# A change to a kernel

A Trainium2 kernel in raw Bass. Each change is traced through the code before it is run; then its result is given, and at the end why.

## The inputs

From the reference program:

~~~python
kernel_name = 'mk_hybrid_d1_jaxref_r8_f778f1'
~~~

The reference program's inputs, by name, type and shape:

~~~text
L0_attn_a_x: float32 [1, 1024, 256]
L0_attn_a_Win: float32 [12320, 256]
L0_attn_a_Wout: float32 [256, 2048]
L0_attn_a_A_log: float32 [32]
L0_attn_a_dt_bias: float32 [32]
L0_attn_a_conv_w_x: float32 [32, 64, 4]
L0_attn_a_conv_w_b: float32 [32, 128, 4]
L0_attn_a_conv_w_c: float32 [32, 128, 4]
L0_attn_b_in_proj_w: float32 [256, 1344]
L0_attn_b_conv_w: float32 [768, 4]
L0_attn_b_conv_b: float32 [768]
L0_attn_b_A_log: float32 [64]
L0_attn_b_D: float32 [64]
L0_attn_b_dt_bias: float32 [64]
L0_attn_b_norm_w: float32 [512]
L0_attn_b_out_proj_w: float32 [512, 256]
L0_ffn_wa: float32 [256, 16]
L0_ffn_rg: float32 [16, 256, 128]
L0_ffn_rgb: float32 [16, 128]
L0_ffn_rw1: float32 [16, 256, 128]
L0_ffn_rb1: float32 [16, 128]
L0_ffn_rw2: float32 [16, 128, 256]
L0_ffn_rb2: float32 [16, 256]
L0_ffn_sg: float32 [2, 256, 128]
L0_ffn_sgb: float32 [2, 128]
L0_ffn_sw1: float32 [2, 256, 128]
L0_ffn_sb1: float32 [2, 128]
L0_ffn_sw2: float32 [2, 128, 256]
L0_ffn_sb2: float32 [2, 256]
~~~

## The kernel

This version passes the check below. Parts that the changes do not touch are left out, as marked.

~~~python
from contextlib import ExitStack
import numpy as np
import concourse.bass as bass
from concourse import mybir
from concourse.alu_op_type import AluOpType as ALU
ACT = mybir.ActivationFunctionType
F32 = mybir.dt.float32
F32R = mybir.dt.float32r
AX_X = mybir.AxisListType.X
P = 128
T, D = 1024, 256
NC = T // P
KD = D // P
TAPS = 4
NS = 128
BANK = 512
HA, PA = 32, 64
PAIRS = HA * PA // P
GROUP = 2
HB, PB = 64, 8
WB = HB * PB
XT = WB // P
QUAD = 32
SUBS = QUAD // PB
E, F, SH = 16, 128, 2
EXPERTS = E + SH
# ... lines 27 to 31 left out
class Mark:
    def __init__(self, sem, value):
        self.sem, self.value = sem, value
class Lane:
    def __init__(self, engine, sem):
        self.engine, self.sem, self.count, self.reached = engine, sem, 0, {}
    def wait(self, *marks):
        for m in flat(marks):
            if m.value > self.reached.get(m.sem.name, 0):
                self.engine.wait_ge(m.sem, m.value)
                self.reached[m.sem.name] = m.value
    def do(self, build, *after, mark=True):
        self.wait(*after)
        instruction = build(self.engine)
        if mark:
            instruction.then_inc(self.sem, 1)
            self.count += 1
        return self.last()
    def last(self):
        return Mark(self.sem, self.count)
    def then(self, build, *after):
        return self.do(build, self.last(), *after)
    def copy(self, stream, dst, src, *after):
        self.wait(*after)
        self.engine.dma_start(dst, src).then_inc(stream.sem, 16)
        stream.count += 16
        return Mark(stream.sem, stream.count)
# ... lines 59 to 63 left out
class Stream:
    def __init__(self, sem):
        self.sem, self.count = sem, 0
class Ring:
    def __init__(self, buffers):
        self.buffers, self.users, self.n = buffers, [[] for _ in buffers], 0
    def take(self):
        i = self.n % len(self.buffers)
        self.n += 1
        before, self.users[i] = self.users[i], []
        return self.buffers[i], before, self.users[i]
def spread(ap, n):
    return ap.unsqueeze(len(ap.shape)).to_broadcast([*ap.shape, n])
def hybrid_block(nc, io):
    with ExitStack() as ctx:
        def sb(name, shape, dtype=F32):
            return ctx.enter_context(nc.sbuf_tensor(name, shape, dtype))
        def sem(name):
            return ctx.enter_context(nc.semaphore(name))
        PE, AC, DV, PO, SP = (Lane(engine, sem(f"{name}_done")) for name, engine in (
# ... lines 84 to 86 left out
        vT = sb("vT", [P, 2, KD, T], F32R)
# ... lines 88 to 96 left out
        bcast = [sb(f"bcast{i}", [P, T])[:, :] for i in range(4)]
# ... lines 98 to 100 left out
        narrow = sb("narrow", [P, 2, KD, HB], F32R)
        arena = sb("arena", [P, ARENA])
        psum = ctx.enter_context(nc.psum_tensor("psum", [P, 8 * BANK], F32))
        wide = Ring([psum[:, 2 * i * BANK:(2 * i + 2) * BANK] for i in range(2)])
        work = Ring([psum[:, i * BANK:(i + 1) * BANK] for i in range(4, 8)])
        scratch_a = nc.dram_tensor("scratch_a", [HA, T], F32).ap()
        scratch_b = nc.dram_tensor("scratch_b", [HB, T], F32).ap()
        scratch_e = [nc.dram_tensor(f"scratch_e{i}", [E, T], F32).ap() for i in range(2)]
        streams = {}
        def stream(name):
            if name not in streams:
                streams[name] = Stream(sem(f"dma_{name}"))
            return streams[name]
        bcast_ring = Ring(list(range(len(bcast))))
        def load_rows(row, *after):
# ... lines 116 to 123 stand in the diff
        m_ident = SP.copy(stream("ident"), ident[:, :], io["ident"])
        m_tri = SP.copy(stream("tri"), tri[:, :], io["tri"])
# ... lines 126 to 132 stand in the diff
                    c = late
                    m = DV.do(lambda e: e.bn_stats(bn6[:, c, :], x[:, c, :]), m_in[c], before)
                    m = DV.do(lambda e: e.bn_aggr(bn2[:, c, :], bn6[:, c, :]), m)
# ... lines 136 to 146 stand in the diff
                    o = bank[:, ((c % 2) * KD + k) * P:((c % 2) * KD + k + 1) * P]
                    m = PE.do(lambda e: e.transpose(o, v[:, c, k * P:(k + 1) * P], ident[:, :]), m_v, m_ident, free)
                if c % 2 == 1:
                    src = bank.rearrange("p (c k t) -> p k c t", c=2, k=KD)
                    hi, lo = (vT[:, i, :, (c - 1) * P:(c + 1) * P].rearrange("p k (c t) -> p k c t", c=2) for i in range(2))
                    m_hi = AC.do(lambda e: e.copy(hi, src), m, before)
                    m = DV.do(lambda e: e.tensor_tensor(lo, src, hi.bitcast(F32), ALU.subtract), m_hi, before)
                    users.append(m)
                    done.append(m)
            return [m_v], done
        def softplus(raw, n, dst, tmp, m):
            pos, e_, u, l = (tmp[i][:, 0:n] for i in range(4))
# ... lines 159 to 171 stand in the diff
            return DV.do(lambda e: e.tensor_tensor(lo, w, hi.bitcast(F32), ALU.subtract), m)
        PRODUCTS = ((0, 0), (1, 0), (0, 1))
        def project_narrow(width, m_w, m_vT):
            i_rows, rows_free, rows_users = bcast_ring.take()
            rows = bcast[i_rows][0:width, :]
            for half in range(2):
                bank, free, users = work.take()
                for n, (k, (i, j)) in enumerate((k, p) for k in range(KD) for p in PRODUCTS):
                    m = PE.do(lambda e: e.matmul(bank[0:width, :], narrow[:, i, k, 0:width],
                                                 vT[:, j, k, half * BANK:(half + 1) * BANK],
                                                 start=(n == 0), stop=(n == 3 * KD - 1)),
                              of_half(m_vT, half), m_w, free, mark=(n == 3 * KD - 1))
                m = AC.do(lambda e: e.copy(rows[:, half * BANK:(half + 1) * BANK], bank[0:width, :]), m, rows_free)
                users.append(m)
            bank, free, users = work.take()
            for c in range(NC):
                m_t = PE.do(lambda e: e.transpose(bank[:, c * width:(c + 1) * width], rows[:, c * P:(c + 1) * P],
                                                  ident[0:width, 0:width]), m, m_ident, free)
            rows_users.append(m_t)
# ... lines 191 to 208 stand in the diff
            m = DV.then(lambda e: e.tensor_tensor(f["lo"], a, f["hi"], ALU.subtract))
            for lhs, m_lhs, src, dst in ((tri, m_tri, "hi", "cumhi"), (tri, m_tri, "lo", "cumlo"),
                                         (ones, m_ones, "hi", "tothi"), (ones, m_ones, "lo", "totlo")):
                bank, free, users = work.take()
                mp = PE.do(lambda e, lhs=lhs, src=src, bank=bank: e.matmul(bank[:, 0:n], lhs[:, :], f[src],
# ... lines 214 to 219 stand in the diff
                        mp = PE.do(lambda e, q=q, bank=bank: e.transpose(
                            bank[:, q * P:(q + 1) * P], f["cumhi"][:, q * P:(q + 1) * P], ident[:, :]), m_c, m_ident, free)
# ... lines 222 to 231 stand in the diff
                DV.then(lambda e: e.tensor_tensor(f["skip"].rearrange("p (h c) -> p h c", c=NC),
                                                  f["t3"].rearrange("p (h c) -> p h c", c=NC), spread(skip, NC),
                                                  ALU.mult), m, m_skip)
# ... lines 235 to 246 stand in the diff
                m = AC.do(lambda e: e.activation(tile_out[:, hs], bank[:, hs], ACT.Identity, scale=w[:, TAPS - 1:TAPS],
                                                 bias=0.0 if bias is None else bias), m_pe[half], m_w, free)
            if spare is not None:
                term, term_free, term_users = spare.take()
                far = TAPS - 1
                m = m_term = AC.do(lambda e: e.activation(term[:, far:T], bank[:, 0:T - far], ACT.Identity, scale=w[:, 0:1], bias=0.0),
                               m_pe, term_free)
            late_silu()
            for s in range(1, TAPS if spare is None else TAPS - 1):
                yield
                m = DV.do(lambda e, s=s: e.scalar_tensor_tensor(
                    out=tile_out[:, s:T], in0=bank[:, 0:T - s], scalar=w[:, TAPS - 1 - s:TAPS - s],
                    in1=tile_out[:, s:T], op0=ALU.mult, op1=ALU.add), m, m_w)
            users.append(m)
            if spare is not None:
                m = PO.do(lambda e: e.tensor_tensor(tile_out[:, far:T], tile_out[:, far:T], term[:, far:T], ALU.add),
                          m, m_term)
                term_users.append(m)
            yield
            silus.append((tile_out, m, marks))
        silus = []
        def late_silu():
            for tile_out, m, marks in silus:
                marks.append(AC.do(lambda e: e.activation(tile_out, tile_out, ACT.Silu), m))
            silus.clear()
        split_ring = Ring([split[:, i] for i in range(SPLITS)])
        def split_tile(raw, m_raw):
            w, free, users = split_ring.take()
            m = AC.do(lambda e: e.copy(w[:, 0], raw), m_raw, free)
            m = PO.do(lambda e: e.tensor_tensor(w[:, 1], raw, w[:, 0].bitcast(F32), ALU.subtract), m, free)
# ... lines 277 to 295 left out
        A = Arena()
        TILES = 6
        CONV = TILES - 1
        w_ring = Ring([A(KD * TILES * P).rearrange("p (k i m) -> p k i m", k=KD, i=TILES) for _ in range(2)])
# ... lines 300 to 302 left out
        wdt = A(KD * HA).rearrange("p (k h) -> p k h", k=KD)
        dtb, alog = A(HA), A(HA)
        raw_a = A(HA * NC)
        small_a = A(13 * HA * NC).rearrange("p (i n) -> p i n", i=13)
        u_ring = Ring([(A(T).rearrange("p (c m) -> p c m", c=NC), A(T).rearrange("p (c m) -> p c m", c=NC))])
        bt_ring = Ring([A(T) for _ in range(2)])
        st_ring = Ring([A(NC * PA).rearrange("p (c m) -> p c m", c=NC) for _ in range(2)])
        y_ring = Ring([A(T).rearrange("p (c m) -> p c m", c=NC) for _ in range(2)])
        y2 = v[:, 0:NC // 2, :].rearrange("p c d -> p (c d)")
        term_ring = Ring([v[:, NC // 2:NC, :].rearrange("p c d -> p (c d)")])
        LIGHT = (1, 3)
        elo2 = A(HA * NC)
        gated = Ring([A(GROUP * T).rearrange("p (g t) -> p g t", g=GROUP) for _ in range(2)])
        wout_ring = Ring([A(GROUP * D).rearrange("p (g d) -> p g d", g=GROUP) for _ in range(2)])
        nrm = [A(2 * NC) for _ in range(2)]
        m_cw = SP.copy(stream("cw"), cw, io["conv_a"])
        m_wdt = SP.copy(stream("wdt"), wdt, io["wdt_a"])
        m_dtb = SP.copy(stream("dtb"), dtb, io["dtb_a"].to_broadcast([P, HA]))
        m_alog = SP.copy(stream("alog"), alog, io["alog_a"].to_broadcast([P, HA]))
        wq = {}
        def load_pair(j):
            w, before, users = w_ring.take()
            wq[j] = (w, SP.copy(stream(f"wa{j % 2}"), w, io["w_a"][j], before), users)
        load_pair(0)
        load_pair(1)
        m_zero = [PO.do(lambda e, b=b: e.memset(b[:, 0, :], 0.0)) for b in st_ring.buffers]
        _, m_vT = layer_norm(m_x, None)
        def project_dt(wdt, m_wdt, H, bias, m_bias, raw):
            m = split_narrow(wdt, m_wdt, H)
            bank, m, users = project_narrow(H, m, m_vT)
            m = DV.do(lambda e: e.tensor_tensor(raw.rearrange("p (h c) -> p h c", c=NC),
                                                bank[:, 0:H * NC].rearrange("p (c h) -> p h c", c=NC),
# ... lines 335 to 344 stand in the diff
        split_a = {}
        def split_weights(j, i):
            for n in range(len(split_a), min(j * TILES + i + SPLITS - 1, PAIRS * TILES)):
                jj, ii = n // TILES, n % TILES
                w, m_w, users = wq[jj]
# ... lines 350 to 355 left out
        def project_pair(j):
            out, free, users = cv_ring.take()
            zt, z_free, z_users = z_ring.take()
            marks = []
            conv_out[j] = (out, marks, users)
            for i in range(CONV):
                bank, m, b_users = project(*split_weights(j, i), m_vT)
                yield from conv(out[:, i, :], bank, m, cw[:, j, i, :], m_cw, free, b_users, marks,
                                spare=term_ring if i in LIGHT else None)
                yield
            bank, m, b_users = project(*split_weights(j, CONV), m_vT)
            yield
            m = AC.do(lambda e: e.activation(zt, bank, ACT.Silu), m, z_free)
            b_users.append(m)
            z_out[j] = (zt, m, z_users)
            late_silu()
            yield
# ... lines 373 to 379 stand in the diff
            m = PO.do(lambda e: e.tensor_tensor(r3, r3, spread(fac("cumhi", h), P), ALU.subtract), m, m_fa)
            m = PO.do(lambda e: e.affine_select(out=r3, in_=r3, compare_op=ALU.is_ge, fill=MASKED, base=0,
                                                pattern=[[0, NC], [1, P]], channel_multiplier=-1), m)
            rows[h] = (buf, m, users)
        def decay_pair(j):
            for h in (2 * j, 2 * j + 1):
                buf, m, users = rows[h]
                rows[h] = (buf, AC.do(lambda e: e.activation(buf, buf, ACT.Exp), m), users)
        def unit(columns, n, after, evacuate):
            bank, free, users = work.take()
            for i in range(n):
                m = PE.do(columns(bank, i), after, free, mark=(i == n - 1))
# ... lines 392 to 398 left out
        def scan_pair(j):
            out, m_cv, cv_users = conv_out.pop(j)
            (U, Ud), u_free, u_users = u_ring.take()
            m_u = []
            def scale_u(q):
# ... lines 404 to 406 left out
                def factor(name):
                    f = fa[name][:, 2 * j * NC:(2 * j + 2) * NC].rearrange("p (g c) -> p c g", g=2)
                    return spread(f[:, cs, :], PA)
# ... lines 410 to 424 left out
            def mix(g, q):
                s = head[g]
                buf, m_e, _ = rows[2 * j + g]
# ... lines 428 to 459 left out
            def outputs(g):
# ... lines 461 to 463 left out
                buf, _, e_users = rows.pop(2 * j + g)
# ... lines 465 to 524 left out
            m = PO.do(lambda e: e.tensor_tensor(nrm[1], nrm[1], fa["elo"][:, pr], ALU.mult), m)
# ... lines 526 to 530 left out
        y2_users, nrm_users = [], []
        m_xa = [None] * (NC // 2)
        def finish_pair(j):
# ... lines 534 to 537 left out
            if j % GROUP == 0:
                gt, g_free, g_users = gated.take()
                wo, w_free, w_users = wout_ring.take()
                m_wo = SP.copy(stream(f"wo{j // GROUP % 2}"), wo, io["wout_a"][j // GROUP], w_free)
                group.update(gt=gt, free=g_free, users=g_users, wo=wo, m_wo=m_wo, w_users=w_users, m=[])
            gt = group["gt"]
            for q in range(2):
                ts = slice(q * BANK, (q + 1) * BANK)
                m = unit(transposes(lambda i: y[:, 4 * q + i, :]), 4, [m_y, m_ident],
                         lambda bank, m: DV.do(lambda e: e.tensor_tensor(gt[:, j % GROUP, ts], bank, zt[:, ts], ALU.mult),
                                               m, m_z, group["free"]))
                group["m"].append(m)
                yield
            y_users.append(PE.last())
            z_users.append(m)
            if j % GROUP == GROUP - 1:
                full.extend((dict(group), q) for q in range(NC // 2))
        full = []
        def project_out(n):
            for _ in range(min(n, len(full))):
# ... lines 558 to 564 left out
                m_xa[q] = unit(products, 2 * GROUP, [g_["m"], g_["m_wo"]],
                               lambda bank, m: DV.do(lambda e: e.tensor_tensor(
                                   xs, bank.rearrange("p (c d) -> p c d", c=2), xs, ALU.add), m, m_xa[q]))
                if q == NC // 2 - 1:
                    g_["users"].append(PE.last())
# ... lines 570 to 575 stand in the diff
            while any(live):
                rate = [done[0] / n_first if live[0] else 9e9, done[1] / n_second if live[1] else 9e9]
                i = 0 if rate[0] <= rate[1] else 1
                if next(live[i], live) is live:
                    live[i] = None
                done[i] += 1
        def pair_steps(j):
            if j + 1 < PAIRS:
                load_decays(j + 1)
            for n, _ in enumerate(scan_pair(j)):
                if n in (10, 15) and j + 1 < PAIRS:
                    exponents_head(2 * (j + 1) + (n == 15))
# ... lines 588 to 599 stand in the diff
        for _ in finish_pair(PAIRS - 1):
            pass
# ... lines 602 to 609 stand in the diff
            wa = G(KD * E).rearrange("p (k e) -> p k e", k=KD)
            gb, ub = G(EXPERTS), G(EXPERTS)
            aff, key, one, comb, c2 = (G(NC * E).rearrange("p (e c) -> p e c", c=NC) for _ in range(5))
            m1, m2, km, den = (G(NC) for _ in range(4))
            combT = G(T)
            b2w = G(D)
            gate_ring = Ring([G(BANK) for _ in range(3)])
            hid_ring = Ring([G(BANK) for _ in range(2)])
            hid2_ring = Ring([split_hid[:, i] for i in range(2)])
            down_ring = Ring([split_down[:, i] for i in range(3)])
            BIAS_AT = 8
            wq = {}
            order = list(range(E, EXPERTS)) + list(range(E))
            def load_expert(p):
                i = order[p]
# ... lines 625 to 639 stand in the diff
            hidden, rowsof = {}, {}
            split_e, split_d = [], {}
            def split_up(i):
                p = order.index(i)
                while len(split_e) < min(p + 2, EXPERTS):
                    (wg, wu, wd), m_w, users = wq[order[len(split_e)]]
                    split_e.append((split_tile(wg, m_w), split_tile(wu, m_w)))
                    w2, free, users2 = down_ring.take()
                    m = AC.do(lambda e: e.copy(w2[:, 0], wd), m_w, free)
                    m = PO.do(lambda e: e.tensor_tensor(w2[:, 1], wd, w2[:, 0].bitcast(F32), ALU.subtract), m, free)
                    users.append(m)
                    split_d[order[len(split_e) - 1]] = (w2, m, users2)
                return split_e[p]
            def up_half(i, half):
                (bg, bu), free, users = up.take()
                for bank, (w, m_w, w_users) in zip((bg, bu), split_up(i)):
                    m = product(bank, w, half, m_w, m_vT, free)
# ... lines 657 to 660 left out
                m_g = AC.do(lambda e: e.activation(gate, bg, ACT.Gelu, bias=gb[:, i:i + 1]), m, m_gb, g_free)
                if i < E:
                    rb, m_rb, rb_users = rowsof[i]
                    m_g = PO.do(lambda e: e.tensor_tensor(gate, gate, rb[:, half * BANK:(half + 1) * BANK], ALU.mult),
                                m_g, m_rb)
                    rb_users.append(m_g)
                m = DV.do(lambda e: e.scalar_tensor_tensor(out=hid, in0=bu, scalar=ub[:, i:i + 1], in1=gate,
                                                           op0=ALU.add, op1=ALU.mult), m, m_g, m_ub, h_free)
# ... lines 669 to 698 left out
            def first_best(src, best, onehot):
                DV.then(lambda e: e.tensor_reduce(best, by_chunk(src), AX_X, ALU.max))
                DV.then(lambda e: e.tensor_tensor(key, src, over_e(best), ALU.is_equal))
                DV.then(lambda e: e.tensor_tensor(by_chunk(key), by_chunk(key),
                                                  revidx[:, :].unsqueeze(1).to_broadcast([P, NC, E]), ALU.mult), m_rev)
                DV.then(lambda e: e.tensor_reduce(km, by_chunk(key), AX_X, ALU.max))
                DV.then(lambda e: e.tensor_tensor(onehot, key, over_e(km), ALU.is_equal))
            routed = {}
            def router():
                bank, m, users = project_narrow(E, m_narrow, m_vT)
                m = AC.do(lambda e: e.activation(aff, bank[:, 0:NC * E].rearrange("p (c e) -> p e c", c=NC), ACT.Exp,
                                                 scale=-1.0), m)
                users.append(m)
                yield
                DV.do(lambda e: e.tensor_scalar(aff, aff, 1.0, None, ALU.add), m)
                DV.then(lambda e: e.reciprocal(aff, aff))
                first_best(aff, m1, one)
                DV.then(lambda e: e.tensor_tensor(comb, one, over_e(m1), ALU.mult))
                DV.then(lambda e: e.scalar_tensor_tensor(out=aff, in0=one, scalar=-4.0, in1=aff,
                                                         op0=ALU.mult, op1=ALU.add))
                yield
                first_best(aff, m2, one)
                DV.then(lambda e: e.tensor_tensor(c2, one, over_e(m2), ALU.mult))
                DV.then(lambda e: e.tensor_tensor(comb, comb, c2, ALU.add))
                DV.then(lambda e: e.tensor_tensor(den, m1, m2, ALU.add))
                DV.then(lambda e: e.reciprocal(den, den))
                m = DV.then(lambda e: e.tensor_tensor(comb, comb, over_e(den), ALU.mult))
                (bank, _), free, users = up.take()
                m = PE.do(lambda e: e.transpose(bank[:, 0:P], comb.rearrange("p e c -> p (e c)"), ident[:, :]), m, free)
                m = DV.do(lambda e: e.tensor_copy(c2.rearrange("p e c -> p (e c)"), bank[:, 0:P]), m)
                users.append(m)
                routed["scr"] = SP.copy(stream("scratch"), scratch_e[n].rearrange("e (c t) -> (e c) t", c=NC),
# ... lines 731 to 740 stand in the diff
                for nxt in order[SH:s // 2 + 3] if "scr" in routed else ():
                    if nxt not in rowsof:
                        rowsof[nxt] = load_rows(scratch_e[n][nxt:nxt + 1, :], routed["scr"])
                up_half(i, half)
                if s == BIAS_AT:
                    for c in range(NC):
                        PE.do(lambda e, c=c: e.matmul(out_cols(c), combT[0:EXPERTS, c * P:(c + 1) * P],
                                                      b2w[0:EXPERTS, :], start=False, stop=False,
                                                      skip_group_check=True), routed["rows"], m_b2)
# ... lines 750 to 753 left out
                if s >= 3 and s % 2 == 1 and s // 2 + 3 < len(order):
                    load_expert(s // 2 + 3)
            m_res = PO.do(lambda e: e.tensor_tensor(x[:, :, :], x[:, :, :], v[:, :, :], ALU.add), m_v)
            m_last = [down_half(*s) for s in steps[-2:]]
            m_out = []
            for q in range(4):
                m = DV.do(lambda e, q=q: e.tensor_tensor(
# ... lines 761 to 770 stand in the diff
        wdt = B(KD * HB).rearrange("p (k h) -> p k h", k=KD)
# ... lines 772 to 783 stand in the diff
        ssq, rms = B(NC), B(NC)
        small_b = B(13 * HB * NC).rearrange("p (i n) -> p i n", i=13)
        raw_b = y.rearrange("p c m -> p (c m)")[:, 0:HB * NC]
        m_cw = SP.copy(stream("cw"), cw, io["conv_b"])
        m_cb = SP.copy(stream("cb"), cb, io["convbias_b"])
        m_nw = SP.copy(stream("nw"), nw, io["norm_b"])
        m_wdt = SP.copy(stream("wdt"), wdt, io["wdt_b"])
        m_dtb = SP.copy(stream("dtb"), dtb, io["dtb_b"].to_broadcast([P, HB]))
        m_alog = SP.copy(stream("alog"), alog, io["alog_b"].to_broadcast([P, HB]))
# ... lines 793 to 799 stand in the diff
                w, before, users = w_ring.take()
                m_w = SP.copy(stream(f"wb{n % 3}"), w, io["w_b"][n], before)
                split_b.append(split_tile(w, m_w))
                users.append(split_b[-1][1])
# ... lines 804 to 810 stand in the diff
            for _ in conv(dst, bank, m, cw[:, i, :], [m_cw, m_cb], None, users, m_cv, bias=cb[:, i:i + 1]):
                pass
        late_silu()
        m_z = []
        for q in range(XT):
            bank, m, users = project_b(6 + q)
            m = AC.do(lambda e, q=q, bank=bank: e.activation(zc[:, q, :], bank, ACT.Silu, scale=0.25), m)
# ... lines 818 to 820 left out
        for q in range(2):
            bank, free, users = work.take()
            for c in range(4 * q, 4 * q + 4):
                m = PE.do(lambda e, c=c, bank=bank: e.transpose(bank[:, (c % 4) * P:(c % 4 + 1) * P],
                                                                Bt[:, c * P:(c + 1) * P], ident[:, :]), m_cv[0], free)
            m = AC.do(lambda e, q=q, bank=bank: e.copy(Bs[:, q * BANK:(q + 1) * BANK], bank), m)
# ... lines 827 to 829 left out
            for c in range(4 * q, 4 * q + 4):
                m = PE.do(lambda e, c=c, bank=bank: e.matmul(bank[:, (c % 4) * P:(c % 4 + 1) * P],
                                                             Bt[:, c * P:(c + 1) * P], Ct[:, c * P:(c + 1) * P],
                                                             start=True, stop=True), m_cv[0:2], free)
            m = AC.do(lambda e, q=q, bank=bank: e.copy(G[:, q * BANK:(q + 1) * BANK], bank), m)
            users.append(m)
            m_g.append(m)
        g3 = G.rearrange("p (c t) -> p c t", t=P)
        m_g = PO.do(lambda e: e.affine_select(out=g3, in_=g3, compare_op=ALU.is_ge, fill=0.0, base=0,
# ... lines 839 to 854 left out
            m = DV.do(lambda e, c=c, bank=bank: e.tensor_tensor(heads(y[:, c, :]), heads(bank), per_head("skip", c),
                                                                ALU.mult), m_t, m_fb)
# ... lines 857 to 862 left out
        for c in range(NC - 1):
# ... lines 864 to 883 left out
            part, p_free, p_users = part_ring.take()
# ... lines 885 to 896 left out
        rows = {}
# ... lines 898 to 934 left out
        def finish_tile(i, pair, m, users):
# ... lines 936 to 944 left out
            for q in range(NC // 4):
                cs = slice(4 * q, 4 * q + 4)
                for c in range(4 * q, 4 * q + 4):
                    elo = fb["elo"].rearrange("p (h c) -> p h c", c=NC)[:, 16 * i:16 * (i + 1), c]
                    m = PO.do(lambda e: e.tensor_tensor(heads(y[:, c, ws]), heads(y[:, c, ws]), spread(elo, PB), ALU.mult), m_t)
            m_yb.append(m)
        late = None
        for n, h in enumerate(by_turn):
            i, s, j = n // 16, n // 4 % SUBS, n % 4
# ... lines 954 to 957 left out
            if n + AHEAD < HB:
                load_head(by_turn[n + AHEAD])
            if n + 3 < HB:
                exponents(by_turn[n + 3])
            if n + 2 < HB:
                decay_head(by_turn[n + 2])
            buf, m, users = rows.pop(h)
            m = DV.do(lambda e: e.tensor_tensor(buf, buf, G, ALU.mult), m, m_g)
            batch.append((buf, m, users))
            if j == 3:
                for c in range(NC):
                    for jj, (buf, m, _) in enumerate(batch):
                        m = PE.do(lambda e: e.matmul(pair[jj * QUAD:(jj + 1) * QUAD, c * P:(c + 1) * P],
                                                     u_padded[:, c, jj, s, :], chunk(buf, c), start=(s == 0 and c % 4 == 0),
                                                     stop=(s == SUBS - 1), skip_group_check=True),
                                  m, m_up, free, mark=(c == NC - 1 and jj == 3))
                for _, _, users in batch:
                    users.append(m)
                batch = []
            if n % 16 == 6 and late is not None:
                finish_tile(*late)
                late = None
# ... lines 980 to 985 stand in the diff
        del bcast_ring.buffers[4:], bcast_ring.users[4:]
        m_sq = []
        for c in range(NC):
            m = AC.do(lambda e, c=c: e.activation(U[:, c, :], y[:, c, :], ACT.Square, accum_out=ssq[:, c:c + 1]),
                      m_yb, PE.last())
        m = PO.do(lambda e: e.tensor_scalar(rms, ssq, 1.0 / WB, None, ALU.mult), m)
        m = PO.do(lambda e: e.tensor_scalar(rms, rms, 1e-5, None, ALU.add), m)
        m_rms = PO.do(lambda e: e.tensor_tensor(rms, rms, neghalf[:, 0:NC], ALU.pow), m)
        m_gt = []
        m_x2 = []
        for q in range(2):
            for i in range(XT):
                bank, free, users = work.take()
                for c in range(4 * q, 4 * q + 4):
                    m = PE.do(lambda e, c=c, i=i, bank=bank: e.transpose(bank[:, (c % 4) * P:(c % 4 + 1) * P],
# ... lines 1001 to 1003 left out
                m = DV.do(lambda e, i=i, ts=ts, bank=bank: e.scalar_tensor_tensor(
                    out=xt[:, i, ts], in0=bank, scalar=nw[:, i:i + 1], in1=zc[:, i, ts], op0=ALU.mult, op1=ALU.mult),
                    m, m_z, m_nw, m_rows_free)
                users.append(m)
                m_gt.append(m)
            for c2 in (4 * q, 4 * q + 2):
                bank, free, users = work.take()
                for c in (c2, c2 + 1):
                    for i in range(XT):
                        m = PE.do(lambda e, c=c, i=i, bank=bank: e.matmul(
                            bank[:, (c % 2) * D:(c % 2 + 1) * D], xt[:, i, c * P:(c + 1) * P], wout[:, i, :],
                            start=(i == 0), stop=(i == XT - 1)), m_gt, m_wout, free)
                for c in (c2, c2 + 1):
                    m_c = DV.do(lambda e, c=c, bank=bank: e.scalar_tensor_tensor(
                        out=x[:, c, :], in0=bank[:, (c % 2) * D:(c % 2 + 1) * D], scalar=rms[:, c:c + 1],
# ... lines 1019 to 1026 stand in the diff
    import concourse.bacc as bacc
    from concourse.bass_utils import run_bass_kernel_spmd
    a = {n: np.ascontiguousarray(np.asarray(t)) for n, t in inputs.items()}
    def k_major(w):
        return w.reshape(KD, P, -1).transpose(1, 0, 2)
    win = a["L0_attn_a_Win"]
    wx, wz = win[:HA * PA], win[HA * PA:2 * HA * PA]
    wb, wc = (win[2 * HA * PA + i * HA * NS:2 * HA * PA + (i + 1) * HA * NS].reshape(PAIRS, 2, NS, D) for i in range(2))
# ... lines 1035 to 1040 left out
    order = [wib[:, 2 * WB:2 * WB + NS], wib[:, 2 * WB + NS:2 * WB + 2 * NS]]
    order += [wib[:, WB + i * P:WB + (i + 1) * P] for i in range(XT)] + [wib[:, i * P:(i + 1) * P] for i in range(XT)]
    cwb, cbb = a["L0_attn_b_conv_w"], a["L0_attn_b_conv_b"]
    tiles_b = [slice(WB, WB + NS), slice(WB + NS, WB + 2 * NS)] + [slice(i * P, (i + 1) * P) for i in range(XT)]
    f = {n: a[f"L0_ffn_{n}"] for n in ("wa", "rg", "rgb", "rw1", "rb1", "rw2", "rb2", "sg", "sgb", "sw1", "sb1",
                                       "sw2", "sb2")}
    def up(routed, shared):
        return np.concatenate([routed, shared]).reshape(EXPERTS, KD, P, F).transpose(0, 2, 1, 3)
    arrays = {
        "x": a["L0_attn_a_x"].reshape(T, D),
        "w_a": w_a,
        "wdt_a": k_major(win[-HA:].T),
        "conv_a": conv_a,
        "dtb_a": a["L0_attn_a_dt_bias"].reshape(1, HA),
        "alog_a": a["L0_attn_a_A_log"].reshape(1, HA),
# ... lines 1056 to 1078 left out
    io = {n: nc.dram_tensor(f"in_{n}", t.shape, F32, kind="ExternalInput").ap() for n, t in arrays.items()}
    io["out"] = nc.dram_tensor("out", (T, D), F32, kind="ExternalOutput").ap()
# ... lines 1081 to 1083 left out
~~~

## The check

Each version is built for the chip and then run in the instruction-level simulator with its race detector on. The run must end, and the outputs must be finite and agree with the reference within bounds. A version can fail by a data race, a semaphore race, a deadlock, NaN or inf, wrong values, a read of memory that it has not written, or a refusal by the build. The simulator fills memory that was never written with NaN and refuses most reads of bytes that still belong to an earlier tile.

## Change 1, to the kernel above

~~~diff
--- before.py
+++ after.py
@@ -116,8 +116,9 @@
             i, before, users = bcast_ring.take()
             m = SP.copy(stream(f"bcast{i}"), bcast[i], row.to_broadcast([P, T]), before, *after)
             return bcast[i], m, users
-        def join():
-            marks = [L.last() for L in (PE, AC, DV, PO)] + [Mark(s.sem, s.count) for s in streams.values()]
+        def queued():
+            return [L.last() for L in (PE, AC, DV, PO)] + [Mark(s.sem, s.count) for s in streams.values()]
+        def join(marks):
             for L in (PE, AC, DV, PO, SP):
                 L.wait(marks)
         m_x = [SP.copy(stream(f"x{c}"), x[:, c, :], io["x"][c * P:(c + 1) * P, :]) for c in range(NC)]
@@ -126,7 +127,7 @@
         m_rev = SP.copy(stream("rev"), revidx[:, :], io["revidx"].to_broadcast([P, E]))
         m_ones = PO.do(lambda e: e.memset(ones[:, :], 1.0))
         m_half = PO.do(lambda e: e.memset(neghalf[:, :], -0.5))
-        def layer_norm(m_in, before):
+        def layer_norm(m_in, before, aside=None):
             done, m_rstd, LATE = [], [], 3
             for late in range(NC + LATE):
                 if late < NC:
@@ -136,11 +137,13 @@
                     m = PO.do(lambda e: e.tensor_scalar(eps_rstd[:, c:c + 1], bn2[:, c, 1:2], 1e-5, None, ALU.add), m)
                     m_rstd.append(PO.do(lambda e: e.tensor_tensor(rstd[:, c:c + 1], eps_rstd[:, c:c + 1],
                                                                   neghalf[:, 0:1], ALU.pow), m, m_half))
+                if late == NC and aside is not None:
+                    aside()
                 c = late - LATE
                 if c < 0:
                     continue
                 m_v = DV.do(lambda e: e.tensor_scalar(v[:, c, :], x[:, c, :], bn2[:, c, 0:1], rstd[:, c:c + 1],
-                                                      ALU.subtract, ALU.mult), m_rstd[c])
+                                                      ALU.subtract, ALU.mult), m_rstd[c], before)
                 if c % 2 == 0:
                     bank, free, users = work.take()
                 for k in range(KD):
@@ -159,13 +162,16 @@
             DV.then(lambda e: e.tensor_scalar(pos, raw, 0.0, None, ALU.max), m)
             m = DV.then(lambda e: e.scalar_tensor_tensor(out=e_, in0=pos, scalar=-2.0, in1=raw, op0=ALU.mult, op1=ALU.add))
             m = AC.do(lambda e: e.activation(e_, e_, ACT.Exp), m)
+            yield
             m = DV.do(lambda e: e.tensor_scalar(u, e_, 1.0, None, ALU.add), m)
             m_l = AC.do(lambda e: e.activation(l, u, ACT.Ln), m)
+            yield
             DV.then(lambda e: e.scalar_tensor_tensor(out=e_, in0=u, scalar=-1.0, in1=e_, op0=ALU.add, op1=ALU.subtract))
             DV.then(lambda e: e.tensor_tensor(pos, pos, l, ALU.add), m_l)
             DV.then(lambda e: e.reciprocal(u, u), m_l)
             DV.then(lambda e: e.tensor_tensor(u, u, e_, ALU.mult))
-            return DV.then(lambda e: e.tensor_tensor(dst, pos, u, ALU.subtract))
+            DV.then(lambda e: e.tensor_tensor(dst, pos, u, ALU.subtract))
+            yield
         def split_narrow(w, m_w, width):
             hi, lo = narrow[:, 0, :, 0:width], narrow[:, 1, :, 0:width]
             m = DV.do(lambda e: e.tensor_copy(hi, w), m_w, PE.last())
@@ -191,18 +197,18 @@
             return bank, m_t, users
         def of_half(m_vT, half):
             return m_vT[half * NC // 4:(half + 1) * NC // 4]
-        def decays(H, raw, m_raw, a_log, m_alog, scratch, small, skip=None, m_skip=None):
+        def decays(f, H, raw, m_raw, a_log, m_alog, scratch, small, skip=None, m_skip=None):
             n = H * NC
-            f = {}
             for i, name in enumerate(("dt", "t0", "t1", "t2", "t3", "hi", "lo", "cumhi", "cumlo", "tothi",
                                       "totlo", "wd", "dec")):
                 f[name] = small[:, i, :]
-            m = softplus(raw, n, f["dt"], [small[:, i, :] for i in range(1, 5)], m_raw)
+            yield from softplus(raw, n, f["dt"], [small[:, i, :] for i in range(1, 5)], m_raw)
             a = f["t0"]
             m_ea = AC.do(lambda e: e.activation(a_log, a_log, ACT.Exp), m_alog)
             DV.then(lambda e: e.scalar_tensor_tensor(out=a.rearrange("p (h c) -> p h c", c=NC),
                                                      in0=f["dt"].rearrange("p (h c) -> p h c", c=NC), scalar=-1.0,
                                                      in1=spread(a_log, NC), op0=ALU.mult, op1=ALU.mult), m_ea)
+            yield
             DV.then(lambda e: e.tensor_scalar(a, a, DECAY_FLOOR, None, ALU.max))
             DV.then(lambda e: e.tensor_scalar(f["hi"], a, QUANTUM, None, ALU.add))
             DV.then(lambda e: e.tensor_scalar(f["hi"], f["hi"], QUANTUM, None, ALU.subtract))
@@ -214,6 +220,7 @@
                                                                            start=True, stop=True), m, m_lhs, free)
                 m_c = DV.do(lambda e, dst=dst, bank=bank: e.tensor_copy(f[dst], bank[:, 0:n]), mp)
                 users.append(m_c)
+                yield
                 if dst == "cumhi":
                     bank, free, users = work.take()
                     for q in range(n // P):
@@ -222,10 +229,12 @@
                     rows = f["t1"]
                     m_r = DV.do(lambda e, bank=bank: e.tensor_copy(rows, bank[:, 0:n]), mp)
                     users.append(m_r)
-                    m_scr = SP.copy(stream("scratch"), scratch.rearrange("(q g) (c t) -> (g c) q t", q=n // P, c=NC),
+                    f["rows"] = SP.copy(stream("scratch"), scratch.rearrange("(q g) (c t) -> (g c) q t", q=n // P, c=NC),
                                     rows.rearrange("p (q t) -> p q t", t=P), m_r)
+                    yield
             AC.do(lambda e: e.activation(f["t2"], f["cumlo"], ACT.Exp), DV.last())
             m = AC.do(lambda e: e.activation(f["t3"], f["cumlo"], ACT.Exp, scale=-1.0))
+            yield
             f["elo"], f["ehi"] = f["t2"], f["t0"]
             if skip is not None:
                 f["skip"] = f["lo"]
@@ -235,12 +244,14 @@
             m_dtl = DV.then(lambda e: e.tensor_tensor(f["t3"], f["t3"], f["dt"], ALU.mult), m)
             f["dtl"] = f["t3"]
             AC.do(lambda e: e.activation(f["ehi"], f["cumhi"], ACT.Exp))
+            yield
             DV.then(lambda e: e.tensor_tensor(f["wd"], f["tothi"], f["cumhi"], ALU.subtract))
             DV.then(lambda e: e.tensor_tensor(f["wd"], f["wd"], f["totlo"], ALU.add))
             m = DV.then(lambda e: e.tensor_tensor(f["dec"], f["tothi"], f["totlo"], ALU.add))
             AC.do(lambda e: e.activation(f["wd"], f["wd"], ACT.Exp), m)
             m = AC.do(lambda e: e.activation(f["dec"], f["dec"], ACT.Exp))
-            return f, [m, m_dtl], m_scr
+            f["marks"] = [m, m_dtl]
+            yield
         def conv(tile_out, bank, m_pe, w, m_w, free, users, marks, bias=None, spare=None):
             for half in range(2):
                 hs = slice(half * BANK, (half + 1) * BANK)
@@ -335,10 +346,8 @@
                                                 spread(bias, NC), ALU.add), m, m_bias)
             users.append(m)
             return m
-        m = project_dt(wdt, m_wdt, HA, dtb, m_dtb, raw_a)
-        fa, m_fa, m_scr = decays(HA, raw_a, m, alog, m_alog, scratch_a, small_a)
-        m = DV.then(lambda e: e.tensor_tensor(elo2, fa["elo"], fa["elo"], ALU.mult), m_fa)
-        m_fa = [m_fa, DV.then(lambda e: e.tensor_scalar(elo2, elo2, 1.0 / PA, None, ALU.mult))]
+        m_raw = project_dt(wdt, m_wdt, HA, dtb, m_dtb, raw_a)
+        fa, m_fa = {}, []
         def fac(name, h):
             return fa[name][:, h * NC:(h + 1) * NC]
         conv_out, z_out, rows, heads_y, group = {}, {}, {}, {}, {}
@@ -373,7 +382,7 @@
         PROJECT_STEPS = 5 * CONV + 2
         def load_decays(j):
             for h in (2 * j, 2 * j + 1):
-                rows[h] = load_rows(scratch_a[h:h + 1, :], m_scr)
+                rows[h] = load_rows(scratch_a[h:h + 1, :], fa["rows"])
         def exponents_head(h):
             buf, m, users = rows[h]
             r3 = buf.rearrange("p (c t) -> p c t", t=P)
@@ -570,6 +579,7 @@
                     g_["w_users"].append(PE.last())
                 yield
         SCAN_STEPS = 25
+        DECAY_STEPS = 13
         def interleave(first, n_first, second, n_second):
             done = [0, 0]
             live = [first, second]
@@ -588,12 +598,17 @@
                 if n == 18 and j + 1 < PAIRS:
                     decay_pair(j + 1)
                 yield
-        load_decays(0)
-        exponents_head(0)
-        exponents_head(1)
-        decay_pair(0)
-        for _ in project_pair(0):
-            pass
+        def first_decays():
+            yield from decays(fa, HA, raw_a, m_raw, alog, m_alog, scratch_a, small_a)
+            DV.then(lambda e: e.tensor_tensor(elo2, fa["elo"], fa["elo"], ALU.mult), fa["marks"])
+            m_fa.extend(fa["marks"] + [DV.then(lambda e: e.tensor_scalar(elo2, elo2, 1.0 / PA, None, ALU.mult))])
+            load_decays(0)
+            exponents_head(0)
+            yield
+            exponents_head(1)
+            decay_pair(0)
+            yield
+        interleave(first_decays(), DECAY_STEPS + 2, project_pair(0), PROJECT_STEPS)
         for j in range(PAIRS):
             interleave(pair_steps(j), SCAN_STEPS, project_pair(j + 1) if j + 1 < PAIRS else None, PROJECT_STEPS)
         norm_pair(PAIRS - 1)
@@ -602,8 +617,10 @@
         for _ in project_out(len(full)):
             pass
         m_xa = [m_xa[c // 2] for c in range(NC)]
-        join()
-        def experts(n, m_in):
+        v_free = [y2_users, term_ring.users, PE.last()]
+        weights_free = w_ring.users
+        def experts(n, m_in, before, weights_free):
+            m_phase = queued()
             G = Arena()
             wg_ring = Ring([tuple(G(KD * F).rearrange("p (k f) -> p k f", k=KD) for _ in range(2)) + (G(D),)
                             for _ in range(4)])
@@ -625,15 +642,9 @@
                 w, before, users = wg_ring.take()
                 got = []
                 for part, name in zip(w, ("wg", "wu", "wd")):
-                    m = SP.copy(stream(f"{name}{p % 4}"), part, io[name][i], before)
+                    m = SP.copy(stream(f"{name}{p % 4}"), part, io[name][i], before, weights_free if p < 4 else None)
                     got.append(m)
                 wq[i] = (w, got, users)
-            m_wa = SP.copy(stream("wa_e"), wa, io["wa_e"])
-            m_gb = SP.copy(stream("gb"), gb, io["gb"])
-            m_ub = SP.copy(stream("ub"), ub, io["ub"])
-            m_b2 = SP.copy(stream("b2"), b2w[0:EXPERTS, :], io["b2"])
-            for i in range(4):
-                load_expert(i)
             banks = [psum[:, i * BANK:(i + 1) * BANK] for i in range(8)]
             up = Ring([(psum[:, 0:BANK], psum[:, BANK:2 * BANK]), (psum[:, 2 * BANK:3 * BANK], psum[:, 3 * BANK:4 * BANK])])
             up.users = [list(wide.users[0]), list(wide.users[1])]
@@ -731,10 +742,16 @@
                                         c2.rearrange("p e c -> p (e c)"), m)
                 routed["rows"] = SP.copy(stream("combT"), combT[0:E, :], scratch_e[n], m_ones_e, routed["scr"])
                 yield
+            for i in range(4):
+                load_expert(i)
+            m_v, m_vT = layer_norm(m_in, before, lambda: split_up(order[0]))
+            join(m_phase)
+            m_wa = SP.copy(stream("wa_e"), wa, io["wa_e"])
+            m_gb = SP.copy(stream("gb"), gb, io["gb"])
+            m_ub = SP.copy(stream("ub"), ub, io["ub"])
+            m_b2 = SP.copy(stream("b2"), b2w[0:EXPERTS, :], io["b2"])
             m_narrow = split_narrow(wa, m_wa, E)
             m_ones_e = DV.do(lambda e: e.memset(combT[0:EXPERTS, :], 1.0))
-            split_up(order[0])
-            m_v, m_vT = layer_norm(m_in, None)
             router_steps = router()
             steps = [(i, half) for i in order for half in range(2)]
             for s, (i, half) in enumerate(steps):
@@ -761,10 +778,16 @@
                     x[:, 2 * q:2 * q + 2, :], banks[4 + q].rearrange("p (c d) -> p c d", c=2),
                     x[:, 2 * q:2 * q + 2, :], ALU.add), m_last[q // 2], m_res)
                 m_out += [m, m]
-            join()
-            return m_out
-        m_x1 = experts(0, m_xa)
+            return m_out, [PE.last(), m_res], G.at
+        m_x1, v_free, experts_end = experts(0, m_xa, v_free, weights_free)
+        m_phase = queued()
         B = Arena()
+        u_padded = B(NC * 4 * SUBS * QUAD).rearrange("p (c j s w) -> p c j s w", c=NC, j=4, s=SUBS)
+        early = u_padded.rearrange("p c j s w -> p (c j s w)")
+        Bt, Ct, Bs = (early[:, i * T:(i + 1) * T] for i in range(3))
+        ud_ring = Ring([early[:, 3 * T + i * WB:3 * T + (i + 1) * WB] for i in range(2)])
+        U = B(NC * WB).rearrange("p (c m) -> p c m", c=NC)
+        assert B.at >= experts_end
         w_ring = Ring([B(KD * P).rearrange("p (k m) -> p k m", k=KD) for _ in range(3)])
         cw = B(6 * TAPS).rearrange("p (i k) -> p i k", k=TAPS)
         cb, nw = B(6), B(XT)
@@ -772,12 +795,7 @@
         dtb, alog, dskip = B(HB), B(HB), B(HB)
         xt = B(XT * T).rearrange("p (i t) -> p i t", i=XT)
         zc = B(XT * T).rearrange("p (i t) -> p i t", i=XT)
-        u_padded = B(NC * 4 * SUBS * QUAD).rearrange("p (c j s w) -> p c j s w", c=NC, j=4, s=SUBS)
-        early = u_padded.rearrange("p c j s w -> p (c j s w)")
-        Bt, Ct, Bs = (early[:, i * T:(i + 1) * T] for i in range(3))
-        ud_ring = Ring([early[:, 3 * T + i * WB:3 * T + (i + 1) * WB] for i in range(2)])
         G, intra = B(T), B(T)
-        U = B(NC * WB).rearrange("p (c m) -> p c m", c=NC)
         y = B(NC * WB).rearrange("p (c m) -> p c m", c=NC)
         st_ring = Ring([B(WB) for _ in range(2)])
         wout = B(XT * D).rearrange("p (i d) -> p i d", i=XT)
@@ -793,7 +811,8 @@
         m_dsk = SP.copy(stream("dskip"), dskip, io["d_b"].to_broadcast([P, HB]))
         m_wout = SP.copy(stream("wo"), wout, io["wout_b"])
         m_cw = DV.do(lambda e: e.tensor_scalar(cw, cw, 0.5, None, ALU.mult), m_cw)
-        _, m_vT = layer_norm(m_x1, None)
+        _, m_vT = layer_norm(m_x1, v_free)
+        join(m_phase)
         def project_b(i):
             while len(split_b) < min(i + 3, 6 + XT):
                 n = len(split_b)
@@ -804,7 +823,10 @@
             return project(*split_b[i], m_vT)
         split_b = []
         m = project_dt(wdt, m_wdt, HB, dtb, m_dtb, raw_b)
-        fb, m_fb, m_scr = decays(HB, raw_b, m, alog, m_alog, scratch_b, small_b, dskip, m_dsk)
+        fb = {}
+        for _ in decays(fb, HB, raw_b, m, alog, m_alog, scratch_b, small_b, dskip, m_dsk):
+            pass
+        m_fb, m_scr = fb["marks"], fb["rows"]
         m_cv = []
         for i, dst in enumerate([Bt, Ct] + [xt[:, q, :] for q in range(XT)]):
             bank, m, users = project_b(i)
@@ -980,6 +1002,7 @@
             if n % 16 == 15:
                 pad_users[:] = [m]
                 late = (i, pair, m, p_users)
+        m_padded_free = PE.last()
         finish_tile(*late)
         del bcast[4:]
         m_rows_free = [bcast_ring.users[i] for i in range(len(bcast_ring.buffers))]
@@ -1019,8 +1042,7 @@
                         in1=x[:, c, :], op0=ALU.mult, op1=ALU.add), m, m_rms)
                     m_x2.append(m_c)
                 users.append(m_c)
-        join()
-        m_x3 = experts(1, m_x2)
+        m_x3, _, _ = experts(1, m_x2, [PE.last(), m_rows_free], m_padded_free)
         m_out = [SP.copy(stream(f"x{c}"), io["out"][c * P:(c + 1) * P, :], x[:, c, :], m_x3[c]) for c in range(NC)]
         SP.wait(m_out)
 def kernel(**inputs):
~~~

### Trace

1. Hunks in order.
- `queued`/`join(marks)`: the mark snapshot is separated from the wait; all five lanes still wait.
- `layer_norm`: an `aside` callback at `late == NC`, and `before` added to the DV write of `v`.
- `softplus`, `decays`: become generators; `decays` fills a caller's dict `f`, with new keys `rows` and `marks`.
- Mixer A: `first_decays` is interleaved with `project_pair(0)`; `m_fa` becomes a list filled later; `DECAY_STEPS = 13`.
- `experts`: takes `before` and `weights_free`; loads four experts, runs layer norm and a first `split_up`, and only then joins; the tail join goes.
- Mixer B: `u_padded` and `U` move to the arena's start with an assert; parameter DMAs and layer norm precede the join.
- End of B: `m_padded_free`; experts(1) gets `[PE.last(), m_rows_free]`.

2. Deadlock. Every mark passed to a `wait` comes from an instruction already emitted, in one Python order. An in-order queue can then only wait on something earlier in that order, so no cycle exists. List marks such as `m_fa` are flattened at wait time. This closes for the whole diff.

3. Generator chain, first trips. Exp of `e_` on AC gives `m`; after the yield, DV `u = e_ + 1` waits `m`. Ln waits `u`; after the next yield, `reciprocal(u, u)` waits `m_l`. `DV.then` waits the latest DV mark, and ops inserted by conv only raise that count, so it still covers the chain's own producer.

4. Does an AC op without a wait lose its order? `activation(f["ehi"], f["cumhi"], Exp)` names no mark. AC already waited `DV.last()` for the `t2` Exp, issued after all four copies `f[dst]` and after the last reads of `t0`. Conv ops on AC between them do not undo that. The `dec` Exp follows a wait on `m`, which is the DV mark of `dec` itself. `marks = [m, m_dtl]` covers `elo` too, since AC's count is cumulative.

5. PSUM in the interleave. Each `work.take()` in `decays` is followed by its matmul, copy and `users.append` before the yield, so no bank is held open across a switch. Conv reads the `bank` that `project` returns, [P, 1024] wide: two banks from 0–3, where `work` is 4–7. The body of `project` is left out, but that width does not fit a work buffer of 512.

6. Names. `fa` is filled before `load_decays(0)` reads `fa["rows"]`, and `m_fa.extend` precedes `exponents_head(0)`. Both finish inside `interleave` before `pair_steps(0)`. The yields count 3 + 1 + 5 + 1 + 1 + 1 = 12 against 13. The number only sets the pace: the loop runs `while any(live)`, so both generators are exhausted whatever the constant.

7. Early expert loads in experts(0). Do they land on live mixer A data? `wg_ring`: 4 × (256 + 256 + 256) = 3072 floats per partition from the arena start. A's first allocation is `w_ring`: 2 × 2·6·128 = 3072. The extents coincide. SP waits `w_ring.users`, both slots, whose last takers are pairs 14 and 15. The lines that append to those lists (350–355) are left out; the printed list is the right object and its readers are the splits.

8. `v` and `vT` in experts(0). `y2` is `v[:, 0:4]` and `term_ring` is `v[:, 4:8]`. `v_free` holds `y2_users`, `term_ring.users` and `PE.last()`. The conv Pool add appends to `term_users` after waiting for AC's write. The new `before` on the DV write of `v` carries these; the `vT` copies on AC and DV also wait `before`, covering PE readers. `y2_users`' appends are left out.

9. `aside` before the join: `split_up(order[0])` splits experts 0 and 1 of `order`. `split_ring` carries its users across phases. `down_ring` is a fresh Ring, so `free` is empty. Can `split_down` still be read by PE from experts(0) when experts(1) writes it? Mixer B's `m_phase = queued()` is taken after experts(0) returned, and `join(m_phase)` makes AC and PO wait those PE marks. For experts(0) no earlier use of `split_down` is printed.

10. After the join in experts, `wa`, `gb`, `ub`, `b2`, `combT` and the gate and hidden rings sit at 3072 and up. SP, DV, AC, PO and PE have all waited the snapshot taken at entry, which includes every mixer mark and DMA stream. Moving those four DMAs below the join is what makes them safe.

11. Removed tail join, experts(0) to B. Layer norm takes work banks 4–7, which DV has just read in `m_out`. `work.users` may not list those reads. The transpose waits `m_v`, a DV mark issued after the `m_out` adds; VectorE is a strict FIFO and the semaphore must count through them, so the reads are over. PE writes precede in PE order. `v`'s readers are PE and `m_res`, both in `v_free`; `x` waits `m_in[c]`.

12. B's arena. `u_padded` is 8·4·4·32 = 4096 and `U` is 8·512 = 4096, ending at 8192. Experts' end: 3072 + 32 + 36 + 640 + 32 + 1024 + 256 + 1536 + 1024 = 7652. The assert holds, and `cw`, `wdt`, `wout` and the rest lie above every expert byte. Older mixer A bytes there are ordered by the experts join that SP and DV made. The allocation set of B is only reordered, so its total is unchanged. `raw_b`, `Bt` and the wide banks come after `join(m_phase)`.

13. Experts(1): loads into 0–3071, inside `u_padded`. The last readers are the head matmuls, the final one marked by `c == NC - 1 and jj == 3`; `m_padded_free = PE.last()` follows it. Its writers were waited for through `m_up`. `U` (4096–8191) is not touched before the join. `before` also holds `m_rows_free`, read before the extra ring entries are deleted, so any rows laid over other tensors are released. Where those rows lie is left out.

14. Semaphore reuse. Streams `wg0..3`, `cw` and `wdt` are used again only after earlier counts were waited by consumers, and SP reaches those through joins, the ring's users or `m_padded_free`. The final store waits `m_x3[c]`, and `SP.wait(m_out)` ends the run.

15. Weighing. No printed line leaves an access unordered or a value changed. The riskiest new access is the expert DMA over mixer B's `u_padded` ahead of the join, closed by `m_padded_free`; next is layer norm's reuse of banks 4–7, closed by the wait on `m_v`. Residual risk lies in left-out aliases of `v`, `vT` and `split_down`. The forecast is a pass.

Verdict before the run: it passes the check (chance of passing: 82 in 100).

### Result

The version passed the check.

## Why change 1 passed

A near version failed with a data race:

~~~text
RaceCondition: Single-core race (core 0)
WRITE(arena) without proper synchronization with prior op READ(arena) which is DVE instruction #860, but this WRITE is only synchronized with DVE instructions through #854. The current op is SDMA packets on HWDGE queue of SP (qSPDynamicHW) engines 0,1,2,3,4,5,6,7,8,9,10,11,12,13,14,15 (#153 on engine 0).
[cut]
~~~

From that version to this one:

~~~diff
--- before.py
+++ after.py
@@ -779,6 +779,6 @@
                     x[:, 2 * q:2 * q + 2, :], ALU.add), m_last[q // 2], m_res)
                 m_out += [m, m]
-            return m_out, [PE.last(), m_res]
-        m_x1, v_free = experts(0, m_xa, v_free, weights_free)
+            return m_out, [PE.last(), m_res], G.at
+        m_x1, v_free, experts_end = experts(0, m_xa, v_free, weights_free)
         m_phase = queued()
         B = Arena()
@@ -787,4 +787,6 @@
         Bt, Ct, Bs = (early[:, i * T:(i + 1) * T] for i in range(3))
         ud_ring = Ring([early[:, 3 * T + i * WB:3 * T + (i + 1) * WB] for i in range(2)])
+        U = B(NC * WB).rearrange("p (c m) -> p c m", c=NC)
+        assert B.at >= experts_end
         w_ring = Ring([B(KD * P).rearrange("p (k m) -> p k m", k=KD) for _ in range(3)])
         cw = B(6 * TAPS).rearrange("p (i k) -> p i k", k=TAPS)
@@ -795,5 +797,4 @@
         zc = B(XT * T).rearrange("p (i t) -> p i t", i=XT)
         G, intra = B(T), B(T)
-        U = B(NC * WB).rearrange("p (c m) -> p c m", c=NC)
         y = B(NC * WB).rearrange("p (c m) -> p c m", c=NC)
         st_ring = Ring([B(WB) for _ in range(2)])
@@ -1042,5 +1043,5 @@
                     m_x2.append(m_c)
                 users.append(m_c)
-        m_x3, _ = experts(1, m_x2, [PE.last(), m_rows_free], m_padded_free)
+        m_x3, _, _ = experts(1, m_x2, [PE.last(), m_rows_free], m_padded_free)
         m_out = [SP.copy(stream(f"x{c}"), io["out"][c * P:(c + 1) * P, :], x[:, c, :], m_x3[c]) for c in range(NC)]
         SP.wait(m_out)
~~~

The easiest place to break is mixer B's parameter DMAs. They are now issued before `join(m_phase)`, so SP has not yet waited for the experts' last reads.

What keeps them safe is placement. In floats per partition, `u_padded` fills 0 to 4095 and `U` fills 4096 to 8191. The experts' allocations end at 7652, so `assert B.at >= experts_end` holds. Every buffer those DMAs write therefore lies above the experts' bytes, and the printed uses of `u_padded` and `U` come after the join.

In the near version `U` stood after `G, intra`, so `w_ring` began at 4096. That put `alog` at 5090 to 5153 and `dskip` at 5154 to 5217. The experts' first gate buffer is 5092 to 5603, and DV reads it as `in1=gate`. The message reports an SP-queue DMA that writes `arena` after DVE read #860 while synchronized only through #854. The pair is likely `alog` (or `dskip`) against a late gate read; the message does not name it.

The deciding rule comes from the message and the code: a DMA that writes bytes an engine has read needs, with no drain or barrier between, a wait that covers the last read of those bytes. Before the change, `join()` at the end of `experts` supplied that wait.

The trace in hindsight. Step 12 decided it: 7652 recounts correctly, as do 4096 + 4096 = 8192 and the conclusion that `cw`, `wdt` and `wout` lie above the experts' bytes. The near run shows that this placement is necessary while the DMAs are issued before the join without their own wait on the last reader, although step 15 ranked other accesses as riskier.

Step 6's count of 12 yields against 13 also recounts. Steps 5, 7, 8, 9 and 13 leaned partly on left-out lines: the body of `project`, the appends to `w_ring.users` and to `y2_users`, earlier uses of `split_down`, and where the extra rows lie. The pass settles these for the simulated run only; a run on a chip is not run.

To carry over. When DMAs are moved ahead of a phase join in a shared arena, add up both phases' layouts and check that every early destination lies above the old phase's end or has its own wait on the last reader.
